# First layer norm's statistics taken straight from the transpose's PSUM bank, with new waits around that bank and the vector engine's weight split moved earlier in the slot

A Trainium2 kernel in raw Bass, reviewed for correctness before it was run.

## The reference

~~~python
import numpy as np
import jax
import jax.numpy as jnp
def _softmax(x, axis=-1):
    return jax.nn.softmax(x, axis=axis)
def _gelu(x):
    return jax.nn.gelu(x, approximate=True)
def _silu(x):
    return jax.nn.silu(x)
def _sigmoid(x):
    return jax.nn.sigmoid(x)
def _layernorm(x, axis=-1, eps=1e-05):
    m = jnp.mean(x, axis=axis, keepdims=True)
    v = jnp.var(x, axis=axis, keepdims=True)
    return (x - m) / jnp.sqrt(v + eps)
def _scatter_add(tgt, idx, src, axis=0):
    return tgt.at[idx].add(src)
def _segment_sum(src, seg, n):
    return jax.ops.segment_sum(src, seg, n)
kernel_name = 'mk_conv_attn_hybrid_d2_conv_nchw1024_r4_29b6e8'
def setup_inputs(seed: int=0):
    np.random.seed(seed)
    _w = jnp.asarray
    def _rec_inputs():
        import jax
        import jax.numpy as jnp
        _gk = jax.random.key(seed)
        x = -0.0003957 + 1 * jax.random.normal(jax.random.fold_in(_gk, 1), (16, 256, 14, 14), jnp.float32)
        return x
    x = _rec_inputs()
    def _L0_conv_setup():
        import jax, jax.numpy as jnp
        import numpy as np
        EPS = 1e-05
        def _conv(x, w, b, stride, pad):
            y = jax.lax.conv_general_dilated(x, w, window_strides=(stride, stride), padding=[(pad, pad), (pad, pad)], dimension_numbers=('NCHW', 'OIHW', 'NCHW'))
            return y + b.reshape(1, -1, 1, 1)
        def _bn(x, gamma, beta):
            mean = jnp.mean(x, axis=(0, 2, 3), keepdims=True)
            var = jnp.var(x, axis=(0, 2, 3), keepdims=True)
            xn = (x - mean) * jax.lax.rsqrt(var + EPS)
            return gamma.reshape(1, -1, 1, 1) * xn + beta.reshape(1, -1, 1, 1)
        key = jax.random.key(seed)
        ks = jax.random.split(key, 8)
        N, Cin, H, W = (16, 256, 14, 14)
        P = 64
        Cout = P * 4
        def kaiming(k, shape):
            fan_in = shape[1] * shape[2] * shape[3]
            return jax.random.normal(k, shape, jnp.float32) * np.float32(np.sqrt(2.0 / fan_in))
        return {'x': jax.random.normal(ks[0], (N, Cin, H, W), jnp.float32), 'w1': kaiming(ks[1], (P, Cin, 1, 1)), 'b1': jnp.zeros((P,), jnp.float32), 'g1': jnp.ones((P,), jnp.float32), 'be1': jnp.zeros((P,), jnp.float32), 'w2': kaiming(ks[2], (P, P, 3, 3)), 'b2': jnp.zeros((P,), jnp.float32), 'g2': jnp.ones((P,), jnp.float32), 'be2': jnp.zeros((P,), jnp.float32), 'w3': kaiming(ks[3], (Cout, P, 1, 1)), 'b3': jnp.zeros((Cout,), jnp.float32), 'g3': jnp.ones((Cout,), jnp.float32), 'be3': jnp.zeros((Cout,), jnp.float32), 'residual_scale': jnp.zeros((1,), jnp.float32)}
    _L0_conv_all = _L0_conv_setup()
    _L0_conv_in = {k: v for k, v in _L0_conv_all.items() if k in ('w1', 'b1', 'g1', 'be1', 'w2', 'b2', 'g2', 'be2', 'w3', 'b3', 'g3', 'be3', 'residual_scale')}
    del _L0_conv_all
    def _L1_attn_setup():
        import jax, jax.numpy as jnp
        import numpy as np
        HEADS = 16
        DIM_HEAD = 16
        SCALE = DIM_HEAD ** (-0.5)
        key = jax.random.key(seed)
        k1, k2, k3 = jax.random.split(key, 3)
        B, N, D = (4, 2048, 256)
        inner = HEADS * DIM_HEAD
        x = jax.random.normal(k1, (B, N, D), dtype=jnp.float32)
        w_qkv = jax.random.normal(k2, (D, 3 * inner), dtype=jnp.float32) * D ** (-0.5)
        w_out = jax.random.normal(k3, (inner, D), dtype=jnp.float32) * inner ** (-0.5)
        b_out = jnp.zeros((D,), dtype=jnp.float32)
        return {'x': x, 'w_qkv': w_qkv, 'w_out': w_out, 'b_out': b_out}
    _L1_attn_all = _L1_attn_setup()
    _L1_attn_in = {k: v for k, v in _L1_attn_all.items() if k in ('w_qkv', 'w_out', 'b_out')}
    del _L1_attn_all
    def _L1_ffn_setup():
        import jax, jax.numpy as jnp
        import numpy as np
        TOP_K = 2
        key = jax.random.key(seed)
        ks = jax.random.split(key, 7)
        E, D, F = (8, 256, 1024)
        B, S = (4, 512)
        s_in = 1.0 / np.sqrt(D)
        s_ff = 1.0 / np.sqrt(F)
        return {'x': jax.random.normal(ks[0], (B, S, D), jnp.float32), 'gate_w': jax.random.normal(ks[1], (D, E), jnp.float32) * s_in, 'gate_b': jax.random.normal(ks[2], (E,), jnp.float32) * 0.01, 'w1': jax.random.normal(ks[3], (E, D, F), jnp.float32) * s_in, 'b1': jax.random.normal(ks[4], (E, F), jnp.float32) * 0.01, 'w2': jax.random.normal(ks[5], (E, F, D), jnp.float32) * s_ff, 'b2': jax.random.normal(ks[6], (E, D), jnp.float32) * 0.01}
    _L1_ffn_all = _L1_ffn_setup()
    _L1_ffn_in = {k: v for k, v in _L1_ffn_all.items() if k in ('gate_w', 'gate_b', 'w1', 'b1', 'w2', 'b2')}
    del _L1_ffn_all
    return {'x': x, 'L0_conv_w1': _L0_conv_in['w1'], 'L0_conv_b1': _L0_conv_in['b1'], 'L0_conv_g1': _L0_conv_in['g1'], 'L0_conv_be1': _L0_conv_in['be1'], 'L0_conv_w2': _L0_conv_in['w2'], 'L0_conv_b2': _L0_conv_in['b2'], 'L0_conv_g2': _L0_conv_in['g2'], 'L0_conv_be2': _L0_conv_in['be2'], 'L0_conv_w3': _L0_conv_in['w3'], 'L0_conv_b3': _L0_conv_in['b3'], 'L0_conv_g3': _L0_conv_in['g3'], 'L0_conv_be3': _L0_conv_in['be3'], 'L0_conv_residual_scale': _L0_conv_in['residual_scale'], 'L1_attn_w_qkv': _L1_attn_in['w_qkv'], 'L1_attn_w_out': _L1_attn_in['w_out'], 'L1_attn_b_out': _L1_attn_in['b_out'], 'L1_ffn_gate_w': _L1_ffn_in['gate_w'], 'L1_ffn_gate_b': _L1_ffn_in['gate_b'], 'L1_ffn_w1': _L1_ffn_in['w1'], 'L1_ffn_b1': _L1_ffn_in['b1'], 'L1_ffn_w2': _L1_ffn_in['w2'], 'L1_ffn_b2': _L1_ffn_in['b2']}
def reference(x, L0_conv_w1, L0_conv_b1, L0_conv_g1, L0_conv_be1, L0_conv_w2, L0_conv_b2, L0_conv_g2, L0_conv_be2, L0_conv_w3, L0_conv_b3, L0_conv_g3, L0_conv_be3, L0_conv_residual_scale, L1_attn_w_qkv, L1_attn_w_out, L1_attn_b_out, L1_ffn_gate_w, L1_ffn_gate_b, L1_ffn_w1, L1_ffn_b1, L1_ffn_w2, L1_ffn_b2):
    import jax
    import jax.numpy as jnp
    def _L0_conv_ref(x, w1, b1, g1, be1, w2, b2, g2, be2, w3, b3, g3, be3, residual_scale):
        import jax, jax.numpy as jnp
        import numpy as np
        EPS = 1e-05
        def _conv(x, w, b, stride, pad):
            y = jax.lax.conv_general_dilated(x, w, window_strides=(stride, stride), padding=[(pad, pad), (pad, pad)], dimension_numbers=('NCHW', 'OIHW', 'NCHW'))
            return y + b.reshape(1, -1, 1, 1)
        def _bn(x, gamma, beta):
            mean = jnp.mean(x, axis=(0, 2, 3), keepdims=True)
            var = jnp.var(x, axis=(0, 2, 3), keepdims=True)
            xn = (x - mean) * jax.lax.rsqrt(var + EPS)
            return gamma.reshape(1, -1, 1, 1) * xn + beta.reshape(1, -1, 1, 1)
        out = jax.nn.relu(_bn(_conv(x, w1, b1, 1, 0), g1, be1))
        out = jax.nn.relu(_bn(_conv(out, w2, b2, 1, 1), g2, be2))
        out = _bn(_conv(out, w3, b3, 1, 0), g3, be3)
        out = jax.nn.softplus(residual_scale)[0] * out
        out = x + out
        return jax.nn.relu(out)
    def _L1_attn_ref(x, w_qkv, w_out, b_out):
        import jax, jax.numpy as jnp
        import numpy as np
        HEADS = 16
        DIM_HEAD = 16
        SCALE = DIM_HEAD ** (-0.5)
        B, N, D = x.shape
        h, d = (HEADS, DIM_HEAD)
        qkv = x @ w_qkv
        q, k, v = jnp.split(qkv, 3, axis=-1)
        def to_heads(t):
            return t.reshape(B, N, h, d).transpose(0, 2, 1, 3).reshape(B * h, N, d)
        q, k, v = map(to_heads, (q, k, v))
        q = jax.nn.softmax(q * SCALE, axis=-1)
        k = jax.nn.softmax(k, axis=-2)
        context = jnp.einsum('bnd,bne->bde', q, k)
        out = jnp.einsum('bde,bnd->bne', context, v)
        out = out.reshape(B, h, N, d).transpose(0, 2, 1, 3).reshape(B, N, h * d)
        return out @ w_out + b_out
    def _L1_ffn_ref(x, gate_w, gate_b, w1, b1, w2, b2):
        import jax, jax.numpy as jnp
        import numpy as np
        TOP_K = 2
        B, S, D = x.shape
        E = gate_b.shape[0]
        flat = x.reshape(-1, D)
        T = flat.shape[0]
        logits = flat @ gate_w + gate_b
        probs = jax.nn.softmax(logits, axis=-1)
        top_p, top_i = jax.lax.top_k(probs, TOP_K)
        top_w = top_p / (jnp.sum(top_p, axis=-1, keepdims=True) + 1e-09)
        rows = jnp.arange(T)[:, None]
        comb = jnp.zeros((T, E), dtype=flat.dtype).at[rows, top_i].add(top_w)
        out = jnp.zeros_like(flat)
        for e in range(E):
            h = jax.nn.gelu(flat @ w1[e] + b1[e], approximate=False)
            y = h @ w2[e] + b2[e]
            out = out + comb[:, e:e + 1] * y
        return out.reshape(B, S, D)
    def _gn(v, G=32, eps=1e-05):
        B_, C_, H_, W_ = v.shape
        g = v.reshape(B_, G, C_ // G, H_, W_)
        m = jnp.mean(g, axis=(2, 3, 4), keepdims=True)
        s = jnp.var(g, axis=(2, 3, 4), keepdims=True)
        return ((g - m) / jnp.sqrt(s + eps)).reshape(v.shape)
    def _ln_c(v, eps=1e-06):
        m = jnp.mean(v, axis=1, keepdims=True)
        s = jnp.var(v, axis=1, keepdims=True)
        return (v - m) / jnp.sqrt(s + eps)
    def _ln_t(v, eps=1e-05):
        m = jnp.mean(v, axis=-1, keepdims=True)
        s = jnp.var(v, axis=-1, keepdims=True)
        return (v - m) / jnp.sqrt(s + eps)
    def _to_tokens(v):
        B_, C_, H_, W_ = v.shape
        return v.reshape(B_, C_, H_ * W_).transpose(0, 2, 1)
    def _from_tokens(t, like):
        B_, C_, H_, W_ = like.shape
        return t.transpose(0, 2, 1).reshape(B_, C_, H_, W_)
    x = _L0_conv_ref(x, L0_conv_w1, L0_conv_b1, L0_conv_g1, L0_conv_be1, L0_conv_w2, L0_conv_b2, L0_conv_g2, L0_conv_be2, L0_conv_w3, L0_conv_b3, L0_conv_g3, L0_conv_be3, L0_conv_residual_scale)
    t = _to_tokens(x)
    t = t + _L1_attn_ref(_ln_t(t), L1_attn_w_qkv, L1_attn_w_out, L1_attn_b_out)
    t = t + _L1_ffn_ref(_ln_t(t), L1_ffn_gate_w, L1_ffn_gate_b, L1_ffn_w1, L1_ffn_b1, L1_ffn_w2, L1_ffn_b2)
    x = _from_tokens(t, x)
    return x
_drawn_inputs = setup_inputs
def setup_inputs(seed=0):
    import zlib
    import numpy as np
    out = dict(_drawn_inputs(seed))
    spreads = {'L0_conv_b1': (0.0, 0.8),
     'L0_conv_g1': (1.0, 0.2),
     'L0_conv_be1': (0.0, 0.1),
     'L0_conv_b2': (0.0, 0.8),
     'L0_conv_g2': (1.0, 0.2),
     'L0_conv_be2': (0.0, 0.1),
     'L0_conv_b3': (0.0, 0.8),
     'L0_conv_g3': (1.0, 0.2),
     'L0_conv_be3': (0.0, 0.1),
     'L1_attn_b_out': (0.0, 0.1)}
    factors = {'L1_ffn_b1': 8.0, 'L1_ffn_b2': 7.712}
    for name, (base, spread) in spreads.items():
        noise = np.random.default_rng([zlib.crc32(name.encode()), seed]).standard_normal(out[name].shape)
        drawn = base * np.exp(spread * noise) if base else spread * noise
        out[name] = jnp.asarray(drawn.astype(out[name].dtype))
    for name, factor in factors.items():
        out[name] = (out[name] * factor).astype(out[name].dtype)
    return out
~~~

## The kernel before

This version passed the check below.

Parts that the change does not touch are left out, as marked.

~~~python
from contextlib import ExitStack
import concourse.bass as bass
from concourse import mybir
F32 = mybir.dt.float32
I32 = mybir.dt.int32
FR = mybir.dt.float32r
U32 = mybir.dt.uint32
ALU = mybir.AluOpType
ACT = mybir.ActivationFunctionType
X = mybir.AxisListType.X
B, C, HW, SIDE = 16, 256, 196, 14
TOKENS = B * HW
MID = 64
HALF = HW // 2
TILES = B * 2
CHUNKS = 8
CW = 2 * HW
HEADS, DH = 16, 16
E, FF = 8, 1024
BN_EPS = LN_EPS = 1e-5
COLS = -(-TOKENS // 128) + 1
NONE = E * COLS
ROW = C + E + 1
SLOTS = (2 * TOKENS - E) // 128 + E
W1HI, W1LO, W2HI, W2LO = 0, 2 * FF, 4 * FF, 6 * FF
WSET = 8 * FF
BSET = FF + C
UNITS = 2 * E
UW = 2 * FF
EARLY = 2
LAG = {"in": 0, "norm": 1, "qkv": 2, "soft": 3, "ctx": 4, "out": 5, "norm2": 6}
STEPS = {
    "in": {"vec": ["mix0", "mix1"], "act": ["relu0", "relu1", "keep"], "pe": ["turn"]},
    "norm": {"vec": ["stat0", "stat1", "agg0", "agg1"], "act": ["norm0", "norm1", "xT"], "pe": ["xT"], "pool": ["bias"]},
    "qkv": {"pe": ["v", "q", "k"]},
    "soft": {"vec": ["kneg", "qmax", "qsub", "qsum", "qrec", "krec"],
             "act": ["v", "kexp0", "kexp1", "qexp", "kT"], "pe": ["kT"], "pool": ["q"]},
    "ctx": {"vec": ["ctx0", "ctx1"], "act": ["proj"], "pe": ["ctx", "proj"]},
    "out": {"vec": ["add"], "pe": ["out"]},
    "norm2": {"vec": ["stat0", "stat1", "agg0", "agg1"], "act": ["norm0", "norm1", "xT"], "pe": ["xT", "logits"]},
    "root": {"vec": ["eps", "seed", "guess"] + [f"newton{k}{m}" for k in range(3) for m in range(3)] + ["shift"]},
    "route": {"vec": ["bias", "max", "sub", "sum", "top0", "top1", "top2", "top3", "at0", "at1", "at2", "at3",
# ... lines 43 to 46 left out
ROUTE_LAG = 8
SLOTS_A = B + 9
RING = 8
XR, YS = 8, 4
SOON = 4
def after(stage, engine, name, i):
    steps = STEPS[stage][engine]
    return i * len(steps) + steps.index(name) + 1
def moe_block(nc, x, w1t, w2t, w3t, norms, res_scale, wqkv, wout, bout, gate_w, gate_b, ew1, ew2, eb, out):
    split_w = nc.dram_tensor("split_weights", [E, 128, 2, 2 * UW], F32, kind="Internal").ap()
    norm_rows = nc.dram_tensor("rows_by_expert", [128 * (NONE + 1), ROW], F32, kind="Internal").ap()
    ctx = ExitStack()
    with ctx:
        def sb(name, shape, dt=F32):
            return ctx.enter_context(nc.sbuf_tensor(name, shape, dt))
        def sem(name):
            return ctx.enter_context(nc.semaphore(name))
        img = sb("img", [128, B, 4 * HW])
        vecs = sb("vecs", [128, 3, 3, 2])
        bst = sb("bst", [128, 2, CHUNKS, 6])
# ... lines 67 to 83 left out
        xT = sb("xT", [128, 2, 2, HW])
        stt = sb("stt", [HALF, 2, 2, 2, 6])
        mv = sb("mv", [HALF, 2, 2, 2, 2])
        sm = sb("sm", [HALF, 2, 4, 2, 2])
# ... lines 88 to 120 left out
        with ExitStack() as scope:
            def mem(name, shape, dt=F32):
                return scope.enter_context(nc.sbuf_tensor(name, shape, dt))
# ... lines 124 to 133 left out
        with ExitStack() as scope:
            def mem(name, shape):
                return scope.enter_context(nc.sbuf_tensor(name, shape, F32))
# ... lines 137 to 155 left out
        ps = ctx.enter_context(nc.psum_tensor("ps", [128, 8, 512], F32))
        psT, psX, psQ, psK, psV = (ps[:, n, :] for n in range(5))
        psE, psC, psL = ps[:, 5, :], ps[:, 6, :], ps[:, 7, :]
        s_x = [sem(f"x_loaded{q}") for q in range(4)]
# ... lines 160 to 174 left out
        S = {st: {en: sem(f"{st}_steps_of_{en}") for en in STEPS[st]} for st in STEPS}
# ... lines 176 to 206 left out
        block = ctx.enter_context(nc.Block())
        def wait_for(eng, stage, engine, name, i):
            if i >= 0:
                eng.wait_ge(S[stage][engine], after(stage, engine, name, i))
        @block.sync
        def _(sp):
            for q in range(4):
                for k in range(2):
                    sp.dma_start(img[:, 4 * q:4 * q + 4, k * HW:(k + 1) * HW],
                                 x[4 * q:4 * q + 4, k * 128:(k + 1) * 128, :].rearrange("b p n -> p b n")
                                 ).then_inc(s_x[q], 16)
# ... lines 218 to 223 left out
            def rest_made(u):
                if u < EARLY:
                    sp.wait_ge(s_lo, u + 1)
                else:
                    sp.wait_ge(s_lo_vec, u - EARLY + 1)
            def load_matrix(u):
                if u >= 2:
# ... lines 231 to 264 left out
            def split_step(u):
                store_parts(u)
                if u + 2 < UNITS:
                    load_matrix(u + 2)
            for u in range(EARLY):
                split_step(u)
            for n in range(SLOTS_A):
                if n + EARLY < UNITS:
                    split_step(n + EARLY)
                i = n - LAG["out"]
                if 0 <= i < B:
                    wait_for(sp, "out", "vec", "add", i)
                    sp.dma_start(out[i * HW:(i + 1) * HW, :].rearrange("(j p) d -> p j d", p=HALF),
                                 img[0:HALF, i, 0:2 * C].rearrange("p (j d) -> p j d", j=2)).then_inc(s_res, 16)
                if n == UNITS - EARLY:
                    for a in range(2):
                        sp.wait_ge(s_split[a], 16 * UNITS // 2)
                    load_expert(0)
                if n == UNITS - EARLY + 2:
                    load_expert(1)
            sp.wait_ge(s_ends, 16)
# ... lines 286 to 294 left out
        def _(pool):
# ... lines 296 to 324 left out
            assert count[0] == NCONST
            def split_rest(u):
                a = u % 2
                pool.wait_ge(s_hi, u + 1)
# ... lines 329 to 333 left out
            pool.wait_ge(s_pl, CHUNKS)
            for u in range(EARLY):
                split_rest(u)
            def norm_bias(i):
                wait_for(pool, "norm", "act", "norm1", i)
                t = img[0:HALF, i, 0:2 * C]
                pool.tensor_tensor(t, t, bo2[:, :, :].rearrange("p j d -> p (j d)"), ALU.add).then_inc(S["norm"]["pool"], 1)
            def soft_q(i):
                p = i % 2
# ... lines 343 to 348 left out
            def send_rows(g, j):
                at = 2 * g % RING + j
                if j == 0:
                    wait_for(pool, "route", "vec", "scale", g)
                    wait_for(pool, "norm2", "act", "norm1", 2 * g + 1)
                    pool.tensor_copy(rows[:, at:at + 2, :, C + E:ROW].bitcast(I32).rearrange("p i j r -> p (i j r)"),
                                     tokid_i[:, 4 * g:4 * g + 4]).then_inc(s_tok, 1)
# ... lines 356 to 363 left out
            for n in range(SLOTS_A):
                if 0 <= n - LAG["norm"] < B:
                    norm_bias(n - LAG["norm"])
                if 0 <= n - LAG["soft"] < B:
                    soft_q(n - LAG["soft"])
# ... lines 369 to 385 left out
        def _(act):
# ... lines 387 to 393 left out
                act.dma_start(w1s[:, :, m * MID:(m + 1) * MID],
                              w1t.rearrange("(k p) m -> p k m", p=128)).then_inc(s_w1, 16)
            act.wait_ge(s_wc, 16 * NCW)
            act.copy(w2c[:, :, 0, :], w2s[:, :, :]).then_inc(s_wh, 1)
            act.copy(w3h[:, :], w3s[:, :]).then_inc(s_wh, 1)
            for u in range(2):
                split_leading(u)
            def apply(layer, c):
                if layer or c >= 2:
                    act.wait_ge(s_pl, CHUNKS * layer + c - 1)
                n = (128, MID)[layer]
                act.activation(relu[0:n, c % 2, :], ps_chunk(c, n), ACT.Relu, bias=coef[0:n, layer, 1, 0:1],
                               scale=coef[0:n, layer, 0, 0:1]).then_inc(s_ca, 1)
            act.wait_ge(s_fin, 1)
            for c in range(CHUNKS):
                apply(0, c)
            act.wait_ge(s_sp, 1)
            act.activation(rs[:, 2:3], rs[:, 1:2], ACT.Exp, scale=-1.0).then_inc(s_sp, 1)
            act.wait_ge(s_sp, 3)
            act.activation(rs[:, 4:5], rs[:, 3:4], ACT.Ln).then_inc(s_sp, 1)
            for c in range(CHUNKS):
                act.wait_ge(s_conv, CHUNKS + c + 1)
                if c >= 2:
                    act.wait_ge(s_cs, c - 1)
                act.copy(cr[0:MID, c % 2, :], ps[MID:128, c, 0:CW]).then_inc(s_cr, 1)
            act.wait_ge(s_fin, 2)
            for c in range(CHUNKS):
                apply(1, c)
            for c in range(CHUNKS):
                for h in range(2):
                    act.wait_ge(s_conv, 2 * CHUNKS + 2 * c + h + 1)
                    act.copy(img[:, 2 * c:2 * c + 2, (2 + h) * HW:(3 + h) * HW],
                             ps_chunk((2 * c + h) % 8).rearrange("p (b n) -> p b n", b=2)).then_inc(s_ca, 1)
            def in_relu(i):
                p = i % 2
                for k in range(2):
                    wait_for(act, "in", "vec", f"mix{k}", i)
                    act.activation(tc[:, p, k, :], tc[:, p, k, :], ACT.Relu,
                                   bias=coef[:, 2, 1, k:k + 1]).then_inc(S["in"]["act"], 1)
            def in_keep(i):
                wait_for(act, "in", "pe", "turn", i)
                act.copy(img[0:HALF, i, 0:2 * C], psT[0:HALF, :]).then_inc(S["in"]["act"], 1)
            def normalise(stage, which, i, n, out):
                act.wait_ge(S["root"]["vec"], n * len(STEPS["root"]["vec"]))
                for j in range(2):
                    act.activation(out[j], img[0:HALF, i, j * C:(j + 1) * C], ACT.Identity,
                                   scale=sm[:, n % 2, 1, which, j:j + 1],
                                   bias=sm[:, n % 2, 3, which, j:j + 1]).then_inc(S[stage]["act"], 1)
            def norm_norm(i, n):
                wait_for(act, "norm", "pe", "xT", i - 2)
                normalise("norm", 0, i, n, [xh[:, i % 2, j, :] for j in range(2)])
            def norm2_norm(i, n):
                if i >= RING:
                    g = (i - RING) // 2
                    act.wait_ge(s_rows[g % (RING // 2)], 128 * (g // (RING // 2) + 1))
                normalise("norm2", 1, i, n, [rows[:, i % RING, j, 0:C] for j in range(2)])
            def norm_xT(i):
                wait_for(act, "norm", "pe", "xT", i)
                wait_for(act, "qkv", "pe", "k", i - 2)
                act.copy(xT[:, i % 2, :, :].rearrange("p k n -> p (k n)"), psX[:, 0:CW]).then_inc(S["norm"]["act"], 1)
            def soft_v(i):
                wait_for(act, "qkv", "pe", "v", i)
                wait_for(act, "out", "pe", "out", i - 3)
                act.copy(vT[:, i % 3, :, :].rearrange("p k n -> p (k n)"), psV[:, 0:CW]).then_inc(S["soft"]["act"], 1)
            def soft_exps(i):
                p = i % 2
                wait_for(act, "soft", "vec", "kneg", i)
                wait_for(act, "soft", "pe", "kT", i - 2)
                for h in range(2):
                    act.activation(ek[:, p, h, :], psK[:, h * HW:(h + 1) * HW], ACT.Exp, bias=kx[:, p, 0, h:h + 1],
                                   accum_out=kx[:, p, 1, h:h + 1]).then_inc(S["soft"]["act"], 1)
                wait_for(act, "soft", "vec", "qsub", i)
                act.activation(qe[:, p, :], qe[:, p, :], ACT.Exp, scale=float(DH) ** -0.5).then_inc(S["soft"]["act"], 1)
            def soft_kT(i):
                p = i % 2
                wait_for(act, "soft", "pe", "kT", i)
                wait_for(act, "ctx", "pe", "ctx", i - 2)
                act.copy(ekt[:, p, :, :].rearrange("p j d -> p (j d)"), psE[0:HALF, :]).then_inc(S["soft"]["act"], 1)
            def ctx_proj(i):
                wait_for(act, "ctx", "pe", "proj", i)
                wait_for(act, "out", "pe", "out", i - 2)
                act.copy(pr[:, i % 2, :, :].rearrange("p k d -> p (k d)"), psE[:, :]).then_inc(S["ctx"]["act"], 1)
            def norm2_xT(i):
                wait_for(act, "norm2", "pe", "xT", i)
                wait_for(act, "norm2", "pe", "logits", i - 2)
                act.copy(xT2[:, i % 2, :, :].rearrange("p k n -> p (k n)"), psL[:, 0:CW]).then_inc(S["norm2"]["act"], 1)
            def route_exp(g):
                wait_for(act, "route", "vec", "sub", g)
                act.activation(rt[:, 0], rt[:, 0], ACT.Exp).then_inc(S["route"]["act"], 1)
            for n in range(SLOTS_A):
                for stage, do in (("soft", soft_v), ("soft", soft_exps), ("in", in_relu),
                                  ("soft", soft_kT), ("norm2", lambda i: norm2_norm(i, n)),
                                  ("norm", lambda i: norm_norm(i, n)), ("in", in_keep), ("ctx", ctx_proj)):
                    if 0 <= n - LAG[stage] < B:
                        do(n - LAG[stage])
                if n >= ROUTE_LAG and n % 2 == 0 and (n - ROUTE_LAG) // 2 < B // 2:
                    route_exp((n - ROUTE_LAG) // 2)
                if n + EARLY < UNITS:
                    split_leading(n + EARLY)
                for stage, do in (("norm", norm_xT), ("norm2", norm2_xT)):
                    if 0 <= n - LAG[stage] < B:
                        do(n - LAG[stage])
            act.activation(rs[:, 2:3], rs[:, 1:2], ACT.Gelu)
            act.wait_ge(s_tab, TAB_ROWS)
# ... lines 498 to 538 left out
            for i in range(3):
                load_rows(i, i)
            for m in range(SLOTS + 2):
                act_slot(m, m % XR)
        @block.tensor
        def _(pe):
            pe.wait_ge(s_w1, 32)
            for c in range(CHUNKS):
                if c % 2 == 0:
                    pe.wait_ge(s_x[c // 2], 32)
                for k in range(2):
                    last = pe.matmul(ps_chunk(c), w1s[:, k, :], img[:, 2 * c:2 * c + 2, k * HW:(k + 1) * HW],
                                     start=(k == 0), stop=(k == 1))
                last.then_inc(s_conv, 1)
            pv = pad[:, :].rearrange("p (b r c) -> p b r c", b=B, c=16)
            pe.wait_ge(s_wl, 2)
            for c in range(CHUNKS):
                pe.wait_ge(s_pl, c + 1)
                for t in range(9):
                    r, d = t // 3, t % 3
                    last = pe.matmul(ps_chunk(c), w2c[:, t, :, :].rearrange("p a o -> p (a o)"),
                                     pv[:, 2 * c:2 * c + 2, r:r + SIDE, d:d + SIDE],
                                     start=(t == 0), stop=(t == 8))
                last.then_inc(s_conv, 1)
            for c in range(CHUNKS):
                for h in range(2):
                    n = 2 * c + h
                    pe.wait_ge(s_ca, CHUNKS + n + 1 if n < 8 else 2 * CHUNKS + n - 7)
                    pe.wait_ge(s_pl, CHUNKS + c + 1)
                    for k, w in enumerate((w3h, w3l)):
                        last = pe.matmul(ps_chunk(n % 8), w[:, h * 128:(h + 1) * 128], mid2[:, c * CW:(c + 1) * CW],
                                         start=(k == 0), stop=(k == 1))
                    last.then_inc(s_conv, 1)
            pe.wait_ge(s_wa, 9 * 16)
            pe.wait_ge(s_const, NCONST)
            pe.wait_ge(s_ca, 4 * CHUNKS)
            def in_turn(i):
                p = i % 2
                wait_for(pe, "in", "act", "relu1", i)
                wait_for(pe, "in", "act", "keep", i - 1)
                for j in range(2):
                    for k in range(2):
                        last = pe.transpose(psT[0:HALF, j * C + k * 128:j * C + (k + 1) * 128],
                                            tc[:, p, k, j * HALF:(j + 1) * HALF], ident[:, :])
                last.then_inc(S["in"]["pe"], 1)
            def norm_xT(i):
                p = i % 2
                wait_for(pe, "norm", "act", "norm1", i)
                wait_for(pe, "norm", "act", "xT", i - 1)
                if i > ROUTE_LAG and i % 2:
                    wait_for(pe, "route", "vec", "pos", (i - ROUTE_LAG) // 2)
                for k in range(2):
                    for j in range(2):
                        last = pe.transpose(psX[:, k * HW + j * HALF:k * HW + (j + 1) * HALF],
                                            xh[:, p, j, k * 128:(k + 1) * 128], ident[0:HALF, 0:HALF])
                last.then_inc(S["norm"]["pe"], 1)
            def qkv_q(i):
                p = i % 2
                wait_for(pe, "norm", "act", "xT", i)
                wait_for(pe, "soft", "vec", "qsub", i - 1)
                for j in range(2):
                    for k in range(2):
                        last = pe.matmul(psQ[0:HALF, j * C:(j + 1) * C], xT[:, p, k, j * HALF:(j + 1) * HALF],
                                         wq[:, k, 0:C], start=(k == 0), stop=(k == 1))
                last.then_inc(S["qkv"]["pe"], 1)
            def qkv_kv(i, dst, off, free):
                p = i % 2
                wait_for(pe, "norm", "act", "xT", i)
                wait_for(pe, "soft", "act", free, i - 1)
                for h in range(2):
                    for k in range(2):
                        last = pe.matmul(dst[:, h * HW:(h + 1) * HW], wq[:, k, off + h * 128:off + (h + 1) * 128],
                                         xT[:, p, k, :], start=(k == 0), stop=(k == 1))
                last.then_inc(S["qkv"]["pe"], 1)
            def soft_kT(i):
                p = i % 2
                wait_for(pe, "soft", "act", "kexp1", i)
                wait_for(pe, "ctx", "act", "proj", i - 2)
                for j in range(2):
                    for h in range(2):
                        last = pe.transpose(psE[0:HALF, j * C + h * 128:j * C + (h + 1) * 128],
# ... lines 620 to 645 left out
            def norm2_xT(i):
                wait_for(pe, "norm2", "act", "norm1", i)
                wait_for(pe, "norm2", "act", "xT", i - 1)
                if i % 2 == 0:
                    wait_for(pe, "route", "vec", "bias", i // 2 - 1)
                for k in range(2):
                    for j in range(2):
                        last = pe.transpose(psL[:, k * HW + j * HALF:k * HW + (j + 1) * HALF],
                                            rows[:, i % RING, j, k * 128:(k + 1) * 128], ident[0:HALF, 0:HALF])
                last.then_inc(S["norm2"]["pe"], 1)
            def norm2_logits(i):
                wait_for(pe, "norm2", "act", "xT", i)
                wait_for(pe, "route", "vec", "bias", i // 2 - 1)
                for j in range(2):
                    at = CW + ((i % 2) * 2 + j) * E
                    for k in range(2):
                        last = pe.matmul(psL[0:HALF, at:at + E], xT2[:, i % 2, k, j * HALF:(j + 1) * HALF],
                                         gw[:, k, :], start=(k == 0), stop=(k == 1))
                last.then_inc(S["norm2"]["pe"], 1)
            def route_rank(g):
                wait_for(pe, "route", "vec", "both", g)
                wait_for(pe, "norm", "act", "xT", min(2 * g + ROUTE_LAG, B - 1))
                pe.matmul(psX[0:HALF, CW:CW + 32], upper[:, :], rt[:, 4].rearrange("p t e -> p (t e)"),
                          start=True, stop=False)
# ... lines 670 to 675 left out
            for n in range(SLOTS_A):
                if n == SLOTS_A - 1:
# ... lines 678 to 680 left out
                    pe.matmul(psV[:, 0:E], ones[:, :], run[:, (B // 2) % 2, :], start=True, stop=True).then_inc(s_cntp, 1)
                for stage, do in (("out", out_out), ("qkv", lambda i: qkv_kv(i, psV, 2 * C, "v"))):
                    if 0 <= n - LAG[stage] < B:
                        do(n - LAG[stage])
                if n >= ROUTE_LAG + 2 and n % 2 == 0 and n < SLOTS_A:
                    route_rank((n - ROUTE_LAG - 2) // 2)
                for stage, lag, do in (("norm2", 1, norm2_logits), ("soft", 0, soft_kT), ("ctx", 0, ctx_ctx), ("qkv", 0, qkv_q),
                                       ("in", 0, in_turn), ("ctx", 0, ctx_proj), ("qkv", 0, lambda i: qkv_kv(i, psK, C, "kexp1")),
                                       ("norm", 0, norm_xT), ("norm2", 0, norm2_xT)):
                    if 0 <= n - LAG[stage] - lag < B:
                        do(n - LAG[stage] - lag)
            def x_turn(i, b, late):
                pe.wait_ge(s_xr[b], (i // XR + 1) * 16 if isinstance(i, int) else late)
# ... lines 694 to 756 left out
        def _(dve):
            V, I = nc.vector, s_sp
# ... lines 759 to 766 left out
            def coefficients(m, parts, halves, mult=None):
                P, H = slice(0, parts), slice(0, halves)
# ... lines 769 to 789 left out
            for c in range(CHUNKS):
                dve.wait_ge(s_conv, c + 1)
                stat(V.bn_stats(bst[:, 0, c, :], ps_chunk(c)))
            dve.wait_ge(s_wc, 16 * NCW)
            coefficients(0, 128, 1)
# ... lines 795 to 805 left out
                                   op1=ALU.max).then_inc(s_sp, 1)
            dve.wait_ge(s_sp, 2)
            V.tensor_scalar(rs[:, 3:4], rs[:, 2:3], 1.0, None, ALU.add).then_inc(s_sp, 1)
            for c in range(CHUNKS):
                dve.wait_ge(s_conv, CHUNKS + c + 1)
                dve.wait_ge(s_cr, c + 1)
                V.tensor_tensor(ps_chunk(c, MID), ps_chunk(c, MID), cr[0:MID, c % 2, :], ALU.add).then_inc(s_cs, 1)
                dve.wait_ge(s_cs, c + 1)
                stat(V.bn_stats(bst[0:MID, 0, c, :], ps_chunk(c, MID)))
            coefficients(1, MID, 1)
            for c in range(CHUNKS):
                dve.wait_ge(s_ca, CHUNKS + c + 1)
                hi = mid2[0:MID, c * CW:(c + 1) * CW]
                V.tensor_copy(hi, relu[0:MID, c % 2, :]).then_inc(s_ph, 1)
                dve.wait_ge(s_ph, CHUNKS + c + 1)
                V.tensor_tensor(mid2[MID:128, c * CW:(c + 1) * CW], relu[0:MID, c % 2, :], hi.bitcast(F32),
                                ALU.subtract).then_inc(s_pl, 1)
            for c in range(CHUNKS):
                for h in range(2):
                    dve.wait_ge(s_ca, 2 * CHUNKS + 2 * c + h + 1)
                    stat(V.bn_stats(bst[:, h, c, :], img[:, 2 * c:2 * c + 2, (2 + h) * HW:(3 + h) * HW]))
            dve.wait_ge(s_sp, 4)
            V.scalar_tensor_tensor(out=rs[:, 5:6], in0=rs[:, 0:1], scalar=0.0, in1=rs[:, 4:5], op0=ALU.max,
                                   op1=ALU.add).then_inc(s_sp, 1)
            dve.wait_ge(s_sp, 5)
            coefficients(2, 128, 2, rs[:, 5:6])
            dve.wait_ge(s_fin, 3)
            dve.wait_ge(s_const, NCONST)
            chains = [iter(()), iter(())]
            def fill():
                for one in chains:
                    next(one, None)
            def in_mix(i):
                p = i % 2
                wait_for(dve, "in", "pe", "turn", i - 2)
                for k in range(2):
                    V.scalar_tensor_tensor(out=tc[:, p, k, :], in0=img[:, i, (2 + k) * HW:(3 + k) * HW],
                                           scalar=coef[:, 2, 0, k:k + 1], in1=img[:, i, k * HW:(k + 1) * HW],
                                           op0=ALU.mult, op1=ALU.add).then_inc(S["in"]["vec"], 1)
                    fill()
            def stats(stage, which, i, n):
                p = n % 2
                for j in range(2):
                    V.bn_stats(stt[:, which, p, j, :], img[0:HALF, i, j * C:(j + 1) * C]).then_inc(S[stage]["vec"], 1)
                    fill()
                for j in range(2):
                    wait_for(dve, stage, "vec", f"stat{j}", i)
                    V.bn_aggr(mv[:, which, p, j, :], stt[:, which, p, j, :]).then_inc(S[stage]["vec"], 1)
                fill()
                wait_for(dve, stage, "vec", "agg1", i)
            def inverse_roots(n, lo, hi):
                def root(ins):
                    ins.then_inc(S["root"]["vec"], 1)
                    r[0] += 1
                W, q = slice(lo, hi), n % 2
                v, y, t, m = (sm[:, q, a, W, :] for a in range(4))
                if n >= 3:
                    wait_for(dve, "norm", "act", "norm1", min(n - 3, B - 1))
                    wait_for(dve, "norm2", "act", "norm1", n - 2 - LAG["norm2"])
                root(V.tensor_scalar(v, mv[:, W, q, :, 1], LN_EPS, None, ALU.add))
                yield
                dve.wait_ge(S["root"]["vec"], r[0])
                root(V.tensor_scalar(y.bitcast(I32), v.bitcast(I32), 1, -1, ALU.logical_shift_right, ALU.bitwise_xor))
                yield
                dve.wait_ge(S["root"]["vec"], r[0])
                root(V.tensor_scalar(y.bitcast(I32), y.bitcast(I32), MAGIC, None, ALU.add))
                for _ in range(3):
                    yield
                    dve.wait_ge(S["root"]["vec"], r[0])
                    root(V.tensor_tensor(t, y, y, ALU.mult))
                    yield
                    dve.wait_ge(S["root"]["vec"], r[0])
                    root(V.scalar_tensor_tensor(out=t, in0=t, scalar=-0.5, in1=v, op0=ALU.mult, op1=ALU.mult))
                    yield
                    dve.wait_ge(S["root"]["vec"], r[0])
                    root(V.scalar_tensor_tensor(out=y, in0=t, scalar=1.5, in1=y, op0=ALU.add, op1=ALU.mult))
                yield
                dve.wait_ge(S["root"]["vec"], r[0])
                root(V.scalar_tensor_tensor(out=m, in0=mv[:, W, q, :, 0], scalar=-1.0, in1=y,
                                            op0=ALU.mult, op1=ALU.mult))
            def soft_maxes(i):
                p = i % 2
                wait_for(dve, "qkv", "pe", "k", i)
                wait_for(dve, "ctx", "vec", "ctx1", i - 2)
# ... lines 890 to 919 left out
            def out_add(i):
                wait_for(dve, "out", "pe", "out", i)
                wait_for(dve, "norm", "pool", "bias", i)
                V.tensor_tensor(img[0:HALF, i, 0:2 * C], psC[0:HALF, :], img[0:HALF, i, 0:2 * C],
                                ALU.add).then_inc(S["out"]["vec"], 1)
            def split_rest(u):
                a = u % 2
                dve.wait_ge(s_hi, u + 1)
# ... lines 928 to 939 left out
            def route_choose(g):
                v = rv[:, g % 2]
                wait_for(dve, "norm2", "pe", "logits", 2 * g + 1)
                sig = step("bias", g)
                V.tensor_tensor(L, psL[0:HALF, CW:CW + 32].rearrange("p (t e) -> p t e", e=E), gb[:, :, :],
# ... lines 945 to 1060 left out
                assert tab[0] == TAB_ROWS, tab[0]
                yield
                dve.wait_ge(s_tab, tab[0])
                link(V.tensor_reduce(tb[:, 1, :], big[:, 0], X, ALU.add))
                link(V.tensor_copy(last_tile[:, :], ntl[:, 1, :]))
                yield
                dve.wait_ge(s_tab, tab[0])
                link(V.tensor_scalar(tb[:, 4, :], tb[:, 1, :], float(E - 1), None, ALU.min))
                yield
                dve.wait_ge(s_tab, tab[0])
                link(V.tensor_copy(tbi[:, 0, :], tb[:, 4, :]))
                link(V.tensor_copy(tb[:, 0, 2:SLOTS + 2], tb[:, 4, 0:SLOTS]))
                yield
                dve.wait_ge(s_tab, tab[0])
                t5 = tb[:, 0, 0:SLOTS + 4].rearrange("p (g t) -> p g t", t=4)
                N4 = SLOTS // 4
                link(V.tensor_copy(packed[:, 0, 1:N4], t5[:, 1:N4, 0]))
                yield
                dve.wait_ge(s_tab, tab[0])
                for n in range(1, 6):
                    src = t5[:, 1:N4, n] if n < 4 else t5[:, 2:N4 + 1, n - 4]
                    link(V.scalar_tensor_tensor(out=packed[:, n % 2, 1:N4], in0=src, scalar=float(8 ** n),
                                                in1=packed[:, (n + 1) % 2, 1:N4], op0=ALU.mult, op1=ALU.add))
                    yield
                    dve.wait_ge(s_tab, tab[0])
                link(V.tensor_copy(packedi[:, 1:N4], packed[:, 1, 1:N4]))
                yield
                dve.wait_ge(s_tab, tab[0])
                link(V.tensor_tensor(is_expert, tb[:, 4, :].unsqueeze(2).to_broadcast([128, 64, E]),
                                     iotf[:, 0:E].unsqueeze(1).to_broadcast([128, 64, E]), ALU.is_equal))
                yield
                dve.wait_ge(s_tab, tab[0])
            for n in range(SLOTS_A):
                i = {stage: n - LAG[stage] for stage in LAG}
                on = {stage: 0 <= i[stage] < B for stage in LAG}
                g = (n - ROUTE_LAG) // 2
                pair = 0 <= g < B // 2
                if n % 2 == 1 and pair:
                    chains[1] = route_top(g)
                if on["norm"]:
                    wait_for(dve, "in", "act", "keep", i["norm"])
                    stats("norm", 0, i["norm"], n)
                if on["norm2"]:
                    wait_for(dve, "out", "vec", "add", i["norm2"])
                    stats("norm2", 1, i["norm2"], n)
                if on["norm"] or on["norm2"]:
                    chains[0] = inverse_roots(n, 0 if on["norm"] else 1, 2 if on["norm2"] else 1)
                    fill()
                if on["soft"]:
                    soft_maxes(i["soft"])
                if on["out"]:
                    out_add(i["out"])
                    fill()
                if on["in"]:
                    in_mix(i["in"])
                if n % 2 == 0 and g >= 1:
                    chains[1] = route_slots(g - 1)
                for _ in chains[0]:
                    next(chains[1], None)
                if on["ctx"]:
                    ctx_ctx(i["ctx"])
                    fill()
                if n % 2 == 0 and pair:
                    for _ in chains[1]:
                        pass
                    chains[1] = route_choose(g)
                    fill()
                if EARLY <= n - 1 + EARLY < UNITS:
                    split_rest(n - 1 + EARLY)
                if on["soft"]:
                    soft_sums(i["soft"])
                if n == SLOTS_A - 1:
                    chains[0] = tile_table()
                for _ in chains[1]:
                    next(chains[0], None)
            for _ in chains[0]:
                pass
            assert tab[0] == TAB_STEPS, tab[0]
            def turned_hidden(i, p):
                for h in range(2):
                    dve.wait_ge(s_hhi, 2 * i + h + 1)
                    part = slice(h * 512, (h + 1) * 512)
                    V.tensor_tensor(hTl[:, p, part], ps[:, 3 + h, :], hTh[:, p, part].bitcast(F32),
                                    ALU.subtract).then_inc(s_hlo, 1)
            def turned(i, p, e):
                dve.wait_ge(s_w, e * LOAD_E + LOAD_E)
                dve.wait_ge(s_xhi, i + 1)
                V.tensor_tensor(xrTl[:, p, :], ps[:, 0, 0:C], xrTh[:, p, :].bitcast(F32), ALU.subtract).then_inc(s_xlo, 1)
            def expert_of(i):
                return dve.value_load(tbi[0:1, 0, bass.ds(i, 1)], min_val=0, max_val=E - 1)
            def experts_of(g):
                six = dve.value_load(packedi[0:1, bass.ds(g, 1)], min_val=0, max_val=8 ** 6 - 1)
                return [(six >> (3 * n)) & (E - 1) for n in range(6)]
            def bias_hidden(i, p, e):
                off = (e & 1) * BSET
                for h in range(2):
                    dve.wait_ge(s_h, 2 * i + h + 1)
                    V.tensor_tensor(hb[:, p, h * 512:(h + 1) * 512], ps[:, 1 + h, :],
                                    bset[:, bass.ds(off + h * 512, 512)], ALU.add).then_inc(s_hb, 1)
            def finish(i, p, b, e):
                off = (e & 1) * BSET
                dve.wait_ge(s_yp, i + 1)
                V.tensor_tensor(yb[:, p, :], ps[:, 5, 0:C], bset[:, bass.ds(off + FF, C)], ALU.add).then_inc(s_y1, 1)
                if not isinstance(i, int) or i >= 2:
                    dve.wait_ge(s_go, i + 2)
                dve.wait_ge(s_y1, i + 1)
                dve.wait_ge(s_meta, i + 1)
                V.tensor_scalar(ys[:, b % YS, :], yb[:, p, :], meta[:, p:p + 1], None, ALU.mult).then_inc(s_y, 1)
            def keep_row_ends(i, p, b, late):
# ... lines 1170 to 1202 left out
NCONST = 25
WPARTS = 4
LOAD_E = 16 * (WPARTS + 1)
NCW = 6
MAGIC = 0x5F3759DF + 1
TAB_ROWS = 21
TAB_STEPS = 34
_NAMES = ["x", "w1t", "w2t", "w3t", "norms", "res_scale", "wqkv", "wout", "bout", "gate_w", "gate_b", "ew1", "ew2", "eb"]
def kernel(x, L0_conv_w1, L0_conv_b1, L0_conv_g1, L0_conv_be1, L0_conv_w2, L0_conv_b2, L0_conv_g2, L0_conv_be2,
# ... lines 1212 to 1235 left out
    for name, value in zip(_NAMES, values):
        a = np.ascontiguousarray(value)
        arrays[f"in_{name}"] = a
        args.append(nc.dram_tensor(f"in_{name}", a.shape, mybir.dt.from_np(a.dtype), kind="ExternalInput").ap())
    args.append(nc.dram_tensor("out_0", (TOKENS + 128, C), F32, kind="ExternalOutput").ap())
# ... lines 1241 to 1245 left out
~~~

## The change

The first layer norm's `bn_stats` used to wait until ScalarE had copied the transposed tokens from `psT` to `img`. Now VectorE reads `psT` as soon as TensorE's turn is done, which takes the copy out of the path to the inverse root. ScalarE's `in_keep` follows the statistics so that the two engines never read the bank together, and the next turn waits for both readers. `split_rest` moves ahead of the point where the root chain is drained.

~~~diff
--- before.py
+++ after.py
@@ -430,9 +430,9 @@
                     wait_for(act, "in", "vec", f"mix{k}", i)
                     act.activation(tc[:, p, k, :], tc[:, p, k, :], ACT.Relu,
                                    bias=coef[:, 2, 1, k:k + 1]).then_inc(S["in"]["act"], 1)
             def in_keep(i):
-                wait_for(act, "in", "pe", "turn", i)
+                wait_for(act, "norm", "vec", "stat1", i)
                 act.copy(img[0:HALF, i, 0:2 * C], psT[0:HALF, :]).then_inc(S["in"]["act"], 1)
             def normalise(stage, which, i, n, out):
                 act.wait_ge(S["root"]["vec"], n * len(STEPS["root"]["vec"]))
                 for j in range(2):
@@ -575,8 +575,9 @@
             def in_turn(i):
                 p = i % 2
                 wait_for(pe, "in", "act", "relu1", i)
                 wait_for(pe, "in", "act", "keep", i - 1)
+                wait_for(pe, "norm", "vec", "stat1", i - 1)
                 for j in range(2):
                     for k in range(2):
                         last = pe.transpose(psT[0:HALF, j * C + k * 128:j * C + (k + 1) * 128],
                                             tc[:, p, k, j * HALF:(j + 1) * HALF], ident[:, :])
@@ -842,12 +843,12 @@
                     V.scalar_tensor_tensor(out=tc[:, p, k, :], in0=img[:, i, (2 + k) * HW:(3 + k) * HW],
                                            scalar=coef[:, 2, 0, k:k + 1], in1=img[:, i, k * HW:(k + 1) * HW],
                                            op0=ALU.mult, op1=ALU.add).then_inc(S["in"]["vec"], 1)
                     fill()
-            def stats(stage, which, i, n):
+            def stats(stage, which, i, n, source):
                 p = n % 2
                 for j in range(2):
-                    V.bn_stats(stt[:, which, p, j, :], img[0:HALF, i, j * C:(j + 1) * C]).then_inc(S[stage]["vec"], 1)
+                    V.bn_stats(stt[:, which, p, j, :], source[:, j * C:(j + 1) * C]).then_inc(S[stage]["vec"], 1)
                     fill()
                 for j in range(2):
                     wait_for(dve, stage, "vec", f"stat{j}", i)
                     V.bn_aggr(mv[:, which, p, j, :], stt[:, which, p, j, :]).then_inc(S[stage]["vec"], 1)
@@ -1097,13 +1098,13 @@
                 pair = 0 <= g < B // 2
                 if n % 2 == 1 and pair:
                     chains[1] = route_top(g)
                 if on["norm"]:
-                    wait_for(dve, "in", "act", "keep", i["norm"])
-                    stats("norm", 0, i["norm"], n)
+                    wait_for(dve, "in", "pe", "turn", i["norm"])
+                    stats("norm", 0, i["norm"], n, psT[0:HALF, :])
                 if on["norm2"]:
                     wait_for(dve, "out", "vec", "add", i["norm2"])
-                    stats("norm2", 1, i["norm2"], n)
+                    stats("norm2", 1, i["norm2"], n, img[0:HALF, i["norm2"], :])
                 if on["norm"] or on["norm2"]:
                     chains[0] = inverse_roots(n, 0 if on["norm"] else 1, 2 if on["norm2"] else 1)
                     fill()
                 if on["soft"]:
@@ -1112,8 +1113,10 @@
                     out_add(i["out"])
                     fill()
                 if on["in"]:
                     in_mix(i["in"])
+                if EARLY <= n - 1 + EARLY < UNITS:
+                    split_rest(n - 1 + EARLY)
                 if n % 2 == 0 and g >= 1:
                     chains[1] = route_slots(g - 1)
                 for _ in chains[0]:
                     next(chains[1], None)
@@ -1124,10 +1127,8 @@
                     for _ in chains[1]:
                         pass
                     chains[1] = route_choose(g)
                     fill()
-                if EARLY <= n - 1 + EARLY < UNITS:
-                    split_rest(n - 1 + EARLY)
                 if on["soft"]:
                     soft_sums(i["soft"])
                 if n == SLOTS_A - 1:
                     chains[0] = tile_table()
~~~

## The check

The check is the build for the chip, then a run in the instruction-level simulator with its race detector on. The run must end, and the outputs must be finite and agree with the reference within bounds. The ways it can end:

A. it passes
B. a data race: two accesses to the same memory (SBUF, PSUM or DRAM) that nothing orders, a PSUM bank conflict among them
C. a semaphore race: a wait that different increments can meet, or an increment or clear that is not ordered with a wait and can change what the wait sees
D. deadlock or hang: instructions wait on each other for ever, whether the build finds the cycle, the simulator stops, or the run times out
E. NaN or inf turns up in an output or on the way
F. wrong values: finite, but they differ from the reference by more than the check allows
G. a read of memory that was never written or still holds another tile's data, or an access out of bounds
H. the build refuses the kernel: no space, an operand or instruction that the hardware rules do not allow, or a check of the builder such as low-precision accumulation
I. the chip stops the program with an error

## The review, before the run

**Bank psT.**
- TensorE writes it in `in_turn(i)`. VectorE reads it after `wait_for(dve, "in", "pe", "turn", ...)`.
- ScalarE reads it after `wait_for(act, "norm", "vec", "stat1", i)`, which is the value 4i+2. That also covers the turn, because VectorE waited for it.
- `in_turn(i+1)` waits for `keep` and `stat1` of i. Writes and reads of the bank never overlap, so there is no bank collision.

**img, from keep to normalise.** The statistics no longer wait for `keep`, so the old path keep → VectorE → root → `norm_norm` is gone. Both ends are on ScalarE, so a replacement path is needed.
- In slot n, VectorE's `split_rest(n+1)` waits on `s_hi`. ScalarE raises it in `split_leading(n+1)` of slot n-1, after `in_keep(n-1)`. The move puts this wait before the drain of `chains[0]`, so the last root step follows it. It holds for n = 1 to 14.
- From n = 5, `out_add(n-5)` gives the same order through TensorE's `out` and ScalarE's `proj(n-5)`, which also follows `in_keep(n-1)`.
- Every slot is therefore covered, provided a later ScalarE completion vouches for an earlier one. A stricter race detector would object here.

**Shapes and numerics.** `source[:, j*C:(j+1)*C]` fits both the 512-wide bank and the 784-wide `img` row. `bn_stats` already reads PSUM in the convolution part. The values are the same fp32 numbers, and nothing unwritten is read.

**Progress: the doubtful place.** `in_keep(n)` runs in ScalarE's slot n, but `stat1(n)` is issued in VectorE's slot n+1 (`LAG["norm"]` is 1). ScalarE now stops in the middle of slot n until VectorE has finished all of slot n and issued both `bn_stats` of slot n+1. Nothing VectorE needs before that may come after `in_keep(n)` in ScalarE's slot n. ScalarE's later work there is `ctx_proj`, `route_exp`, `split_leading`, `norm_xT` and `norm2_xT`.

- `soft_maxes`, `out_add`, `ctx_ctx` and `split_rest` need ScalarE work of slot n-1 or earlier, or work ahead of `in_keep(n)`: safe.
- `soft_sums` needs the exponentials at the head of slot n: safe.
- `in_turn(n)` needs `relu1(n)`, which is ahead of `in_keep`: safe.
- `route_choose(g)` needs logits 2g+1, hence `norm2_xT` of slot n-1: safe.
- `route_exp(g)` is **not** safe. It is issued in slot n = 2g+8, after `in_keep(n)`.

Take g = 0, slot 8:
1. ScalarE reaches `in_keep(8)` and waits for `stat1(8)`, the value 8·4+2 = 34. `route_exp(0)` is queued behind it.
2. VectorE starts `route_choose(0)` in slot 8, and `for _ in chains[1]` drains it before the slot ends. The route steps run `bias, max, sub, sum, top0...`, and `sum` must follow ScalarE's exp, which works in place on `rt[:, 0]`.
3. If `sum` is in `route_choose`, VectorE stops in slot 8 and never reaches `stat1(8)`.
4. If `sum` opens `route_top(0)`, VectorE enters slot 9 and issues `stat0(8)`, reaching 33. The `fill()` between the two `bn_stats` then advances `chains[1]` into the wait for exp. `stat1(8)` is behind that wait.

Either way VectorE waits for `route_exp(0)`, ScalarE waits for 34, and neither can move. TensorE and the queues then stall behind them. The old wait on `turn(8)` depended only on TensorE's slot 8, so the cycle is new.

The generator bodies are not shown. The only escape is a `route_top` whose first segment does not wait for exp, so that the wait falls after `stat1`. The listed step order makes that unlikely. Slots 0 to 7 have no routing and would run normally.

The least trusted place is the new wait in `in_keep`, standing ahead of `route_exp` in ScalarE's slot.

Chances: A 0.10, B 0.14, C 0.02, D 0.70, E 0.01, F 0.01, G 0.01, H 0.01, I 0.00.

Forecast: D

## The result

The version deadlocked.

~~~text
DeadlockException: Deadlock detected!
simulate(): machine quiescent with 35 timeline(s) still parked — deadlock:
  core 0 I-137: parked on SemWait { wait: SyncWait { sync_type: semaphore, id: 155, ant_name: Some("leading_part_made"), wait_mode: sem_ge_imm, wait_value: Some(11), wait_reg: None }, receive_overhead_ns: 0 }
  core 0 I-1457: parked on SemWait { wait: SyncWait { sync_type: semaphore, id: 122, ant_name: Some("norm_steps_of_vec"), wait_mode: sem_ge_imm, wait_value: Some(34), wait_reg: None }, receive_overhead_ns: 8 }
  core 0 I-1459: parked on DeviceAcquire { device: Engine { engine: Activation, component: WAIT_STAGE }, role: OTHER, parts: DeviceParts { mask: 65535, mode: 0 } }
  core 0 I-17160: parked on SemWait { wait: SyncWait { sync_type: semaphore, id: 141, ant_name: Some("route_steps_of_act"), wait_mode: sem_ge_imm, wait_value: Some(1), wait_reg: None }, receive_overhead_ns: 7 }
  core 0 I-17161: parked on DeviceAcquire { device: Engine { engine: DVE, component: WAIT_STAGE }, role: OTHER, parts: DeviceParts { mask: 65535, mode: 0 } }
  core 0 I-17162: parked on DeviceAcquire { device: Engine { engine: DVE, component: WAIT_STAGE }, role: OTHER, parts: DeviceParts { mask: 65535, mode: 0 } }
  core 0 I-17163: parked on DeviceAcquire { device: Engine { engine: DVE, component: WAIT_STAGE }, role: OTHER, parts: DeviceParts { mask: 65535, mode: 0 } }
  core 0 I-17164: parked on DeviceAcquire { device: Engine { engine: DVE, component: WAIT_STAGE }, role: OTHER, parts: DeviceParts { mask: 65535, mode: 0 } }
  core 0 I-17165: parked on DeviceAcquire { device: Engine { engine: DVE, component: WAIT_STAGE }, role: OTHER, parts: DeviceParts { mask: 65535, mode: 0 } }
  core 0 I-17167: parked on DeviceAcquire { device: Engine { engine: DVE, component: WAIT_STAGE }, role: OTHER, parts: DeviceParts { mask: 65535, mode: 0 } }
  core 0 I-17169: parked on DeviceAcquire { device: Engine { engine: DVE, component: WAIT_STAGE }, role: OTHER, parts: DeviceParts { mask: 65535, mode: 0 } }
  core 0 I-17171: parked on DeviceAcquire { device: Engine { engine: DVE, component: WAIT_STAGE }, role: OTHER, parts: DeviceParts { mask: 65535, mode: 0 } }
  core 0 I-3857: parked on DeviceAcquire { device: Engine { engine: PE, component: WAIT_STAGE }, role: OTHER, parts: DeviceParts { mask: 65535, mode: 0 } }
  core 0 I-3857: parked on SemWait { wait
~~~

## The repair

A later version passed the same check. Against the failing version:

~~~diff
--- before.py
+++ after.py
@@ -477,23 +477,26 @@
                 wait_for(act, "norm2", "pe", "xT", i)
                 wait_for(act, "norm2", "pe", "logits", i - 2)
                 act.copy(xT2[:, i % 2, :, :].rearrange("p k n -> p (k n)"), psL[:, 0:CW]).then_inc(S["norm2"]["act"], 1)
             def route_exp(g):
                 wait_for(act, "route", "vec", "sub", g)
                 act.activation(rt[:, 0], rt[:, 0], ACT.Exp).then_inc(S["route"]["act"], 1)
             for n in range(SLOTS_A):
                 for stage, do in (("soft", soft_v), ("soft", soft_exps), ("in", in_relu),
                                   ("soft", soft_kT), ("norm2", lambda i: norm2_norm(i, n)),
-                                  ("norm", lambda i: norm_norm(i, n)), ("in", in_keep), ("ctx", ctx_proj)):
+                                  ("norm", lambda i: norm_norm(i, n))):
                     if 0 <= n - LAG[stage] < B:
                         do(n - LAG[stage])
                 if n >= ROUTE_LAG and n % 2 == 0 and (n - ROUTE_LAG) // 2 < B // 2:
                     route_exp((n - ROUTE_LAG) // 2)
+                for stage, do in (("in", in_keep), ("ctx", ctx_proj)):
+                    if 0 <= n - LAG[stage] < B:
+                        do(n - LAG[stage])
                 if n + EARLY < UNITS:
                     split_leading(n + EARLY)
                 for stage, do in (("norm", norm_xT), ("norm2", norm2_xT)):
                     if 0 <= n - LAG[stage] < B:
                         do(n - LAG[stage])
             act.activation(rs[:, 2:3], rs[:, 1:2], ACT.Gelu)
             act.wait_ge(s_tab, TAB_ROWS)
             for a in range(RING // 2 - 1):
                 act.wait_ge(s_rows[a], 128 * len(range(a, B // 2, RING // 2)))
~~~

## Which parts matter

Each of these was run through the same check:

- only the part of the repair at lines 486 to 486 (from `("norm", lambda i: norm_norm(i, n)), ("in", in_keep), ("ctx", ctx_proj`) of the failing version: deadlocked, as before
- only the part of the repair at lines 491 to 491 (from `if n + EARLY < UNITS:`) of the failing version: failed with a data race ("RaceCondition: Single-core race (core 0) / WRITE(img) without proper synchronization with prior op WRITE(img) which is Activation instruction #51, but this WRITE is only synchronized with Activation instructions through #50. / Prior Instruction I-1248 : ACT TensorCopy wait:S[norm_steps_of_vec]>=2 out=[dt.float32@img_set:[[12544, 98], [1, 512]]] in=[dt.float32@ps_set:[[4096, 98], [1, 512]]]  update:S[in_steps_of_act]++1")

## Why

The fault is the new wait in `in_keep`, together with where ScalarE calls it:

`wait_for(act, "norm", "vec", "stat1", i)`

**Code order, ScalarE, slot 8.** The failing loop issues `in_keep(8)`, then `ctx_proj(4)`, then `route_exp(0)`, then `split_leading(10)`. `route_exp` first runs here because `ROUTE_LAG = 8` and n must be even.

**Code order, VectorE.** The route work of pair 0 starts in slot 8 with `route_choose(0)`. Because `LAG["norm"]` is 1, `stat1(8)` is issued only in slot 9. The route step that needs the exponential is ahead of `stat1(8)`.

**The cycle.**
- `in_keep(8)` waits for 8·4 + 1 + 1 = 34 on `norm_steps_of_vec`. That is the parked wait of I-1457.
- A VectorE instruction waits for `route_steps_of_act` to reach 1 (I-17160), with other VectorE instructions parked behind it at `WAIT_STAGE`. In the code shown, only `route_exp` raises that semaphore, and the value 1 is its first increment, pair 0.
- `route_exp(0)` stands behind `in_keep(8)`, and `stat1(8)` stands behind the VectorE wait. Neither engine can advance.

The wait on `leading_part_made` for 11 is downstream. By its name it is `s_hi`, whose value 11 belongs to unit 10, and `split_leading(10)` is also behind `in_keep(8)`.

Before the change `in_keep(8)` waited for `turn(8)`. The turn's own waits were for `relu1(8)` and `keep(7)`, both earlier on ScalarE, and that version passed the check.

**The repair.** It takes `in_keep` and `ctx_proj` out of the first list and calls them in a second loop after `route_exp`. ScalarE now issues the exponential before it stops for `stat1`, so VectorE passes its route wait and reaches `stat1(8)`. The wait that keeps the two engines off `psT` stays in place. This cures the order and silences nothing.

**The part runs.** The two edits are halves of one move.
- With only the edit at line 486, `in_keep` and `ctx_proj` are never called. The run deadlocks, and its message is not shown. By the code it must be another deadlock: `in_turn(1)` waits for `relu1` of image 1, the value 5, and without the increment of `keep` of image 0 the semaphore stands at 4. ScalarE cannot raise it further, because its `norm_xT(0)` waits for TensorE's `norm_xT(0)`, which is queued behind `in_turn(1)`.
- With only the insertion at line 491, both functions are called twice per image. The race is between two writes to `img`. The prior one waits for `norm_steps_of_vec>=2`, which is `stat1` of image 0, so the run stops well before slot 8. It says nothing against the complete repair.

Moving `in_keep` alone would probably be enough, because `ctx_proj` already stood ahead of `route_exp` in the version that passed. That is not run. The new wait in `in_turn`, the `source` argument of `stats` and the earlier `split_rest` all remain in the passing version and are not the cause.

The evidence does not settle whether VectorE parked at the end of slot 8, in `route_choose(0)`, or in slot 9 between `stat0(8)` and `stat1(8)`. The route bodies are left out, and the message prints no line.

## On a chip

It would hang on a chip too: the cycle is in the semaphore waits and the program order of two engines. The Trainium skill's page "PSUM — Partial Sum Buffer" says the ScalarE and VectorE queues are strict FIFO, so neither engine can step past its parked wait. No chip run is shown.

## The review in hindsight

The forecast was right, with the right cause. The deciding step was to place `in_keep(n)` in ScalarE's slot n and `stat1(n)` in VectorE's slot n+1. The review then went through everything ScalarE issues after `in_keep` and asked whether VectorE needs it first. That singled out `route_exp(0)` in slot 8 and the value 34, and the tool printed both sides of the cycle.

It left two possibilities open for the exact VectorE position, which the code shown could not decide, and both lead to the same cycle. It also left a residual chance of a race on `img` between `in_keep` and `norm_norm`. The repaired version keeps the same waits and passes, so this checker accepts that order. No real flaw.

## What to carry to other kernels

When a wait is changed to follow another engine's later step, list everything queued behind that wait on its own engine. Then check whether the other engine needs any of it, directly or through a third engine, before it reaches the awaited step. In a software pipeline, count the slot on both sides: here the producer's step is one slot later than the wait, so all its remaining work in between counts. Stages that start late can hide such a cycle, so also trace the first trip on which each of them becomes active.
